# A change to a kernel

A Trainium2 kernel in raw Bass. Each change is traced through the code before it is run; then its result is given, and at the end why.

## The inputs

From the reference program:

~~~python
kernel_name = 'mk_adaln_d2_jaxref_r4_3f2461'
~~~

The reference program's inputs, by name, type and shape:

~~~text
L0_attn_query: float32 [8, 512, 256]
L0_attn_W_Q: float32 [16, 256, 1]
L0_attn_W_K: float32 [16, 256, 1]
L0_attn_W_V: float32 [16, 256, 64]
L0_attn_W_O: float32 [256, 64, 16]
L0_ffn_router_w: float32 [256, 4]
L0_ffn_router_b: float32 [4]
L0_ffn_w1: float32 [4, 256, 1024]
L0_ffn_w3: float32 [4, 256, 1024]
L0_ffn_w2: float32 [4, 1024, 256]
L0_c: float32 [8, 256]
L0_wmod: float32 [256, 1536]
L1_attn_w_qkvw: float32 [256, 1024]
L1_attn_w_out: float32 [256, 256]
L1_ffn_Wr: float32 [256, 8]
L1_ffn_br: float32 [8]
L1_ffn_W1: float32 [8, 256, 1024]
L1_ffn_W2: float32 [8, 1024, 256]
L1_c: float32 [8, 256]
L1_wmod: float32 [256, 1536]
~~~

## The kernel

This version passes the check below. Parts that the changes do not touch are left out, as marked.

~~~python
import math
import concourse.bass as bass
from concourse import mybir
fp32 = mybir.dt.float32
i32 = mybir.dt.int32
f16 = mybir.dt.float16
ALU = mybir.AluOpType
ACT = mybir.ActivationFunctionType
AX = mybir.AxisListType
B, S, D = 8, 512, 256
T = B * S
NT = T // 128
PI = math.pi
BIGW = 39680
class Sem:
    def __init__(self, sem):
        self.sem, self.n = sem, 0
    def up(self, by):
        self.n += by
        return (self, self.n)
class Queue:
    def __init__(self, name):
        self.name, self.items, self.done, self.seen = name, [], None, {}
    def wait(self, *tokens):
        most = {}
        def collect(ts):
            for t in ts:
                if isinstance(t, list):
                    collect(t)
                elif t is not None:
                    most[t[0]] = max(most.get(t[0], 0), t[1])
        collect(tokens)
        for sem, n in most.items():
            if self.seen.get(sem, 0) < n:
                self.seen[sem] = n
                self.items.append(lambda e, s=sem.sem, n=n: e.wait_ge(s, n))
    def __call__(self, f, *after, mark=True):
        self.wait(*after)
        if not mark:
            self.items.append(f)
            return None
        t = self.done.up(1)
        self.items.append(lambda e, f=f, s=t[0].sem: f(e).then_inc(s, 1))
        return t
    def dma(self, sem, out, in_, *after):
        self.wait(*after)
        t = sem.up(16)
        self.items.append(lambda e: e.dma_start(out, in_).then_inc(sem.sem, 16))
        return t
    def scatter(self, sem, out, idx, in_, *after):
        self.wait(*after)
        t = sem.up(16)
        self.items.append(lambda e: e.indirect_dma_start(
            out, bass.IndirectOffsetOnAxis(idx, 0), in_, None).then_inc(sem.sem, 16))
        return t
    def gather(self, sem, out, in_, idx, *after):
        self.wait(*after)
        t = sem.up(16)
        self.items.append(lambda e: e.indirect_dma_start(
            out, None, in_, bass.IndirectOffsetOnAxis(idx, 0)).then_inc(sem.sem, 16))
        return t
    def play(self, e):
        for f in self.items:
            f(e)
class Ring:
    def __init__(self, bufs):
        self.bufs, self.free, self.i = bufs, [[] for _ in bufs], -1
    def next(self):
        self.i = (self.i + 1) % len(self.bufs)
        free, self.free[self.i] = self.free[self.i], []
        return self.bufs[self.i], free, self.free[self.i]
def program(nc, x_in, wqk_in, wv_in, wo_in, rw_in, rb_in, w1_in, w3_in, w2_in, c0_in, m0_in,
# ... lines 73 to 75 left out
    with ctx:
        def sb(name, shape, dt=fp32):
            return ctx.enter_context(nc.sbuf_tensor(name, shape, dt))
        def sem(name):
            return Sem(ctx.enter_context(nc.semaphore(name)))
        X = sb("X", [128, NT, D])
        BIG = sb("BIG", [128, BIGW])
# ... lines 83 to 90 left out
        MOD = sb("MOD", [8, 2, 6 * D])
# ... lines 92 to 99 left out
        ps = [ctx.enter_context(nc.psum_tensor(f"ps{i}", [128, 512], fp32)) for i in range(8)]
        def dram(name, shape, dt=fp32):
            return nc.dram_tensor(name, shape, dt, kind="Internal").ap()
        def shaped(v, shape):
            if len(shape) == 1:
                return v
            names = "abcdef"[:len(shape)]
            return v.rearrange(f"p ({' '.join(names)}) -> p {' '.join(names)}",
                               **{k: s for k, s in zip(names[1:], shape[1:])})
        def view(off, *shape, dt=None, parts=128):
            n = math.prod(shape)
            words = n // 2 if dt == f16 else n
            assert off + words <= BIGW, (off, shape)
            v = BIG[0:parts, off:off + words]
            return shaped(v.bitcast(dt) if dt is not None else v, shape)
        class Area:
            def __init__(self, start):
                self.at = start
            def __call__(self, *shape, dt=None, parts=128):
                v = view(self.at, *shape, dt=dt, parts=parts)
                n = math.prod(shape)
                self.at += (n + 1) // 2 if dt == f16 else n
                return v
            def ring(self, n, *shape, dt=None):
                return Ring([self(*shape, dt=dt) for _ in range(n)])
            def pair(self, *shape):
                return self(*shape, dt=f16), self(*shape, dt=f16)
            def pairs(self, n, *shape):
                return Ring([self.pair(*shape) for _ in range(n)])
        pe, dve, act, pool, sp = (Queue(n) for n in ("pe", "dve", "act", "pool", "sp"))
        def phase_sems(n):
            for q in (pe, dve, act, pool):
                q.done = sem(f"{q.name}_{n}")
        def now(*queues):
            return [(q.done, q.done.n) for q in (queues or (pe, dve, act, pool)) if q.done.n]
        def mm(out, lhsT, rhs, start, stop, *after, mark=False):
            return pe(lambda e: e.matmul(out, lhsT, rhs, start=start, stop=stop, skip_group_check=True),
                      *after, mark=mark)
        def mm3(out, lhs, rhs, start, stop, *after, mark=False):
            mm(out, lhs[0], rhs[0], start, False, *after)
            mm(out, lhs[0], rhs[1], False, False)
            return mm(out, lhs[1], rhs[0], False, stop, mark=mark)
        def tp(out, in_, *after, mark=False, n=128):
            return pe(lambda e: e.transpose(out, in_, ident[0:n, 0:n]), *after, mark=mark)
        def tp16(out, in_, *after, mark=False):
            return pe(lambda e: e.transpose(out, in_, ident16[:, :]), *after, mark=mark)
        def copy(q, out, in_, *after):
            if q is act:
                return act(lambda e: e.activation(out, in_, ACT.Copy), *after)
            return q(lambda e: e.tensor_copy(out, in_), *after)
        def tt(q, out, a, b, op, *after):
            return q(lambda e: e.tensor_tensor(out, a, b, op), *after)
        def split(pair, src, q_lo, *after):
            h = copy(act, pair[0], src, *after)
            return [h, tt(q_lo, pair[1], src, pair[0], ALU.subtract, h)]
        def bank(i, *shape, dt=None):
            n = math.prod(shape)
            if dt == f16:
                return shaped(ps[i][:, 0:n // 2].bitcast(f16), shape)
            return shaped(ps[i][:, 0:n], shape)
        def bc(ap, axis, n):
            a = ap.unsqueeze(axis)
            shape = list(a.shape)
            shape[axis] = n
            return a.broadcast_to(shape)
        def pipeline(n, stages, begin=0, end=None):
            steps = n + len(stages) - 1
            for t in range(begin, steps if end is None else min(end, steps)):
                for s in reversed(range(len(stages))):
                    if 0 <= t - s < n:
                        stages[s](t - s)
# ... lines 171 to 176 left out
        WM = area(2, 2, 6 * D)
        CS = area(2, D, parts=8)
        cT = area(2, 2, 8)
        GT = area(2, 2, D, parts=8)
# ... lines 181 to 184 left out
        def load_x(i):
            xt.append(sp.dma(l_x[i], X[:, 8 * i:8 * i + 8, :], xv[:, 8 * i:8 * i + 8, :]))
# ... lines 187 to 200 left out
        def affine(ap, cmp, fill, base, pattern, cm, *after):
            return pool(lambda e: e.affine_select(out=ap, in_=ap, compare_op=cmp, fill=fill, base=base,
                                                  pattern=pattern, channel_multiplier=cm), *after)
        def iota(ap, pattern, base=0, cm=0, *after):
            return pool(lambda e: e.iota(ap, pattern, base=base, channel_multiplier=cm,
                                         allow_small_or_imprecise_dtypes=True), *after)
# ... lines 207 to 223 left out
        def mod_columns(l):
            pc = bank(4, 4, 8)
            for blk in range(4):
                for k in range(2):
                    t_m = mm(pc[:, blk, :], WM[:, l, k, 128 * blk:128 * blk + 128], cT[:, l, k, :],
                             k == 0, k == 1, t_cT, t_wm[l], modt, mark=(k == 1))
            yield
            a = copy(dve, modT[:, l, :, :], pc, t_m)
            modt.append(dve(lambda e: e.tensor_scalar(modT[:, l, 2:4, :], modT[:, l, 2:4, :], 1.0, None, ALU.add), a))
        def mod_rows(l, j):
            for k in range(2):
                t_m = mm(ps[1 + j][0:8, :], cT[:, l, k, :], WM[:, l, k, 512 * j:512 * j + 512],
                         k == 0, k == 1, t_cT, t_wm[l], t_row[j], mark=(k == 1))
            yield
            t_row[j] = copy(dve, MOD[:, l, 512 * j:512 * j + 512], ps[1 + j][0:8, :], t_m)
        gview = MOD.rearrange("b l (u v d) -> b l u v d", u=2, v=3)[:, :, :, 2, :]
        cview = MOD.rearrange("b l (u v d) -> b l u v d", u=2, v=3)[:, :, :, 1, :]
        def mod_gates(l):
            g = gview[:, l]
            t1 = dve(lambda e: e.tensor_scalar(GT[:, l], g, -1.0, None, ALU.mult), t_row)
            t1 = tt(dve, GT[:, l], GT[:, l], g, ALU.max, t1)
            t1 = dve(lambda e: e.tensor_scalar(GT[:, l], GT[:, l], 0.25, None, ALU.max), t1)
            t2 = dve(lambda e: e.tensor_scalar(g, g, 0.0, 2.0, ALU.is_ge, ALU.mult), t1)
            t2 = dve(lambda e: e.scalar_tensor_tensor(out=g, in0=g, scalar=-1.0, in1=GT[:, l],
                                                      op0=ALU.add, op1=ALU.mult), t2)
            t_mods.append(dve(lambda e: e.tensor_scalar(cview[:, l], cview[:, l], 1.0, None, ALU.add), t2))
        bn_last = [None] * 4
        def tile_stats(i, *ready):
            r = i % 4
            a = dve(lambda e: e.bn_stats(bnst[:, r, :], X[:, i, :]), bn_last[r], *ready)
            bn_last[r] = dve(lambda e: e.bn_aggr(stat[:, i, :], bnst[:, r, :]), a)
            return bn_last[r]
        def rstd_of(i, j, *ready):
            a = dve(lambda e: e.tensor_scalar(rstd[:, i:j], stat[:, i:j, 1], 1e-5, None, ALU.add), *ready)
            a = act(lambda e: e.activation(rstd[:, i:j], rstd[:, i:j], ACT.Sqrt), a)
            return dve(lambda e: e.reciprocal(rstd[:, i:j], rstd[:, i:j]), a)
        def xnorm(dst, i, *after):
            return dve(lambda e: e.tensor_scalar(dst, X[:, i, :], stat[:, i, 0:1], rstd[:, i:i + 1],
                                                 ALU.subtract, ALU.mult), *after)
        def settled(i, y, t_rstd, n=8):
            a = tile_stats(i, y)
            if i % n == n - 1:
                t_rstd.extend([rstd_of(i + 1 - n, i + 1, a)] * n)
# ... lines 267 to 270 left out
            def first(n):
                xn, free, users = xn_ring.next()
                got[n] = xn, xnorm(xn, tiles[n], t_stats(tiles[n]), free), users
            def second(n):
                xn, a, users = got[n]
                bk, bfree, busers = banks.next()
                for k in range(2):
                    m = tp(bk[:, k * 128:(k + 1) * 128], xn[:, k * 128:(k + 1) * 128], a, bfree, mark=(k == 1))
                users.append(m)
                got[n] = bk, m, busers
# ... lines 281 to 295 left out
            def fourth(n):
                v, a, vusers = got[n]
                hi, lo, src = place(n, v)
                got[n] = hi, lo, src, copy(act, hi, src, a), vusers
            def fifth(n):
                hi, lo, src, a, vusers = got.pop(n)
                a = tt(lo_by[l], lo, src, hi, ALU.subtract, a)
                vusers.append(a)
                ends.append(a)
            return [first, second, third, fourth, fifth]
        def gates(l, which, bk, b, *after):
            return mm(bk[:, 0:256], sel[0:8, b, :], MOD[0:8, l, (2 + 3 * which) * D:(3 + 3 * which) * D],
                      True, True, t_mods[l], t_sel, *after, mark=True)
        def slab_list(l):
            E, ins = ((4, ((w1_in, 2), (w3_in, 2), (w2_in, 8))), (8, ((v1_in, 2), (v2_in, 8))))[l]
            return [(x, n, w[x].rearrange("(k p) n -> p k n", p=128), k) for x in range(E) for n, (w, k) in enumerate(ins)]
        WD = [dram("WD0", [128, 4 * 3 * 4096], f16), dram("WD1", [128, 8 * 2 * 4096], f16)]
# ... lines 313 to 319 left out
            def load(c):
                x, n, src, k, hf = todo[c]
                st, free, users = stage.next()
                got[c] = st, sp.dma(st_sem[c % 2], shaped(st, (k // 2, 2048 // k)),
                                    src[:, hf * k // 2:(hf + 1) * k // 2, :], free), users
# ... lines 325 to 340 left out
        QC = area(NT, 32)
        QS = area(NT, 32)
        TH = area(NT, 32)
        DN = TH[:, 0:16, :].rearrange("p a b -> p (a b)").rearrange("p (t n) -> p t n", n=16)
# ... lines 345 to 348 left out
        YG = area.ring(2, D)
        GB = area(8, D)
# ... lines 351 to 353 left out
        def x_stats(i):
            a = tile_stats(i, xt[i // 8])
            if i % 4 == 3:
                ts.extend([rstd_of(i - 3, i + 1, a)] * 4)
        for i in range(8):
            x_stats(i)
        for _ in mod_columns(0):
            pass
        t_w = []
        def weight(pair, a, b):
            t_w.extend(split([w.rearrange("p a b -> p (a b)") for w in pair], wst[:, a:b], dve, t_lw))
# ... lines 365 to 368 left out
        stages = norm_T(0, lambda n, v: (hTh[:, :, n * 128:(n + 1) * 128], hTl[:, :, n * 128:(n + 1) * 128], v),
                        (xn0, vr0), tr, lambda i: ts[i], range(NT), t_hT)
        qkp = [bank(i, 16, 32) for i in (0, 5)]
        t_qks = []
        def hT_of(i, k):
            return hTh[:, k, i * 128:(i + 1) * 128], hTl[:, k, i * 128:(i + 1) * 128]
        def qk_of(i):
            for k in range(2):
                m = mm3(qkp[i // 16][:, i % 16, :], hT_of(i, k), (Wqk[0][:, k, :], Wqk[1][:, k, :]),
                        k == 0, k == 1, t_hT[i], t_w, t_cT, mark=(k == 1))
            t_qks.append(m)
        grb = Ring([ps[1], ps[2], ps[3]])
        def gate_rows(b):
            bk, bfree, busers = grb.next()
            g = gates(0, 0, bk, b, t_row, bfree)
            yield
            a = copy(dve, GB[:, b, :], bk[:, 0:256], g)
            busers.append(a)
        def later(f, *args):
            yield
            f(*args)
# ... lines 390 to 395 left out
        stages = [stages[0], idle, *stages[1:4], idle, stages[4], idle, qk_of]
# ... lines 397 to 409 left out
        KVF = area.ring(2, 2, 1024)
        KVP = area.pairs(3, 2, 1024)
        cks = view(area.at, 2, 2, NT, 16, dt=f16)
        TM = area.ring(2, 2, 1024)
        HT = area.pairs(2, 8, 128)
# ... lines 415 to 419 left out
        vr.free = [list(modt), list(t_th)]
        tr2 = tr
        t_kv0 = now(pe, dve, act, pool)
        def heads_of(ap, n=8):
            return ap.rearrange("p (h e) -> p h e", e=64)
        def l0_values(i):
# ... lines 426 to 428 left out
            for hf in range(2):
# ... lines 430 to 433 left out
                for j, q in ((0, QC), (1, QS)):
# ... lines 435 to 439 left out
                    users.extend(s_)
                    ends.extend(s_)
            return kvp, ends, pusers
        vals = [l0_values(0)]
# ... lines 444 to 461 left out
        def l0_out(i, hd, t_hd, hd_users):
            ht, hfree, husers = HT.next()
            cp = []
            for q in range(2):
# ... lines 466 to 469 left out
                hd_users.append(a)
                s_ = split([h[:, 4 * q:4 * q + 4, :] for h in ht], bk[:, :].rearrange("p (j n) -> p j n", j=4), dve, a, hfree)
                busers.extend(s_)
                cp.append(s_)
            return ht, cp, husers
        def l0_proj(i, ht, cp, husers):
            bk, bfree, busers = vr.next()
            for j in range(8):
                m = mm3(bk[:, 0:256], [h[:, j, :] for h in ht], [w[:, j, :] for w in Wo],
                        j == 0, j == 7, cp[j // 4], bfree, mark=(j == 7))
            husers.append(m)
            yg, yfree, yusers = YG.next()
            y = tt(dve, yg, bk[:, 0:256], GB[:, i // 4, :], ALU.mult, m, yfree)
            busers.append(y)
            y = tt(dve, X[:, i, :], X[:, i, :], yg, ALU.add, y)
            yusers.append(y)
            return y
        t_x = []
        late = None
        steps = converter(0, stage, halves, pool)
        for i in range(NT):
            kv, ends, kusers = vals[i]
# ... lines 492 to 500 left out
            for j, q in ((0, QC), (1, QS)):
                for hf in range(2):
                    reads.append(tt(dve, heads_of(tm[:, j, hf * 512:hf * 512 + 512]), heads_of(ps[2 * j + hf][:, :]),
                                    bc(q[:, i, 8 * hf:8 * hf + 8], 2, 64), ALU.mult, m, tfree))
            if late is not None:
                got = l0_out(*late)
            if i + 2 < NT:
# ... lines 508 to 512 left out
                        for m2 in range(2):
                            end = j == 1 and hf == 1 and m2 == 1
                            m = mm(ps[2 * j + hf][:, :], atri[:, :], kv[m2][:, j, hf * 512:hf * 512 + 512], False, True,
                                   reads, t_atri, mark=end)
            kusers.append(m)
            t_hd = tt(dve, tm[:, 0], tm[:, 0], tm[:, 1], ALU.add, reads)
            if late is not None:
                settled(late[0], l0_proj(late[0], *got), t_x)
            late = (i, tm[:, 0], t_hd, tusers)
            if 2 <= i < 2 + len(steps):
                steps[i - 2]()
        got = l0_out(*late)
        settled(late[0], l0_proj(late[0], *got), t_x)
        t_conv = [[(s_, s_.n) for s_ in sv_sem]]
        def moe(l, E, CH, w_rt, b_rt, gated, ready, t_x, t_wd, outs, beside, feed=None):
            NS = CH * NT + E - 1
            nslab = 3 if gated else 2
            span = 2 * nslab * 2048
            HB = dram(f"HB{l}", [T, 2 * D], f16)
            YT = dram(f"YT{l}", [(CH * NT + NS) * 128, D])
            area = Area(E * span // 2)
            SL = [area(NT) for c in range(CH)]
            GV = [area(NT) for c in range(CH)]
            ei = area(NS).bitcast(i32)
            gi = area(NS).bitcast(i32)
            yi = area(NS).bitcast(i32)
            base = area.at
            l_r = sem(f"l_r{l}")
            RWf = area(2, E)
            RW = area.pair(2, E)
            RB = area(E)
            sp.dma(l_r, RWf, w_rt.rearrange("(k p) n -> p k n", p=128), ready)
            t_r = sp.dma(l_r, RB, b_rt.unsqueeze(0).broadcast_to([128, E]), ready)
            t_rw = split([w.rearrange("p a b -> p (a b)") for w in RW], RWf.rearrange("p a b -> p (a b)"), dve, t_r, ready)
            LG = area(NT, E)
            HR = area.ring(4, D)
            HP = area.ring(4, 2, D, dt=f16)
            HTR = area.ring(2, 4, 128, dt=f16)
            assert not l or area.at <= 35968
            HBv = HB.rearrange("(t p) d -> p t d", p=128)
            everything = now()
            trb = Ring([ps[6], ps[7]])
            trb.free = [list(everything) for _ in range(2)]
            scb = Ring([ps[4], ps[5]])
            scb.free = [list(everything) for _ in range(2)]
            lgp = bank(0, NT, E)
            l_hb = [sem(f"l_hb{l}_{i}") for i in range(4)]
            l_ew = sem(f"l_ew{l}")
            t_ew = []
            def weights_in(i):
                if l and i >= 20:
                    i = i + 1 if i < 31 else 20
                n = E * span // 32
                t_ew.append(sp.dma(l_ew, BIG16[:, i * n:(i + 1) * n], WD[l][:, i * n:(i + 1) * n], ready, t_wd,
                                   t_feed if i == 20 else None))
            def rows_T(src, *after):
                bk, bfree, busers = trb.next()
                b16 = shaped(bk[:, 0:256].bitcast(f16), (4, 128))
                for k in range(4):
                    m = tp16(b16[:, k, :], src[:, k * 128:(k + 1) * 128], *after, bfree, mark=(k == 3))
                return b16, m, busers
            got, t_lg, t_feed = {}, [], None
            def scale_rows(b):
                sc, sfree, susers = scb.next()
                got[f"sc{b}"] = sc, susers, mm(sc[:, :], sel[0:8, b, :], MOD[0:8, l, 3 * D:5 * D], True, True,
                                               t_mods[l], t_sel, sfree, mark=True)
            def h_rows(i):
                b = i // 4
                if i % 4 == 2 and b < 7:
                    scale_rows(b + 1)
                sc, susers, t_sc = got[f"sc{b}"]
                h, hfree, husers = HR.next()
                a = dve(lambda e: e.scalar_tensor_tensor(out=h, in0=X[:, i, :], scalar=stat[:, i, 0:1], in1=sc[:, 256:512],
                                                         op0=ALU.subtract, op1=ALU.mult), t_x[i], t_sc, hfree, ready)
                a = dve(lambda e: e.scalar_tensor_tensor(out=h, in0=h, scalar=rstd[:, i:i + 1], in1=sc[:, 0:256],
                                                         op0=ALU.mult, op1=ALU.add), a)
                if i % 4 == 3:
                    susers.append(a)
                got[i] = h, a, husers
            def h_split(i):
                h, a, husers = got[i]
                hp, pfree, pusers = HP.next()
                s_ = split((hp[:, 0, :], hp[:, 1, :]), h, pool, a, pfree)
                husers.extend(s_)
                flat = hp.rearrange("p a b -> p (a b)")
                pusers.append(sp.dma(l_hb[i % 4], HBv[:, i, :], flat, s_))
                if l == 0 and i >= 22:
                    weights_in(i - 22)
                if l and i < 19:
                    weights_in(i + 12)
                got[i] = flat, s_, pusers
            def h_turn(i):
                flat, s_, pusers = got[i]
                b16, m, busers = rows_T(flat, s_)
                pusers.append(m)
                got[i] = b16, m, busers
            def h_copy(i):
                b16, m, busers = got[i]
                ht, tfree, tusers = HTR.next()
                a = copy(act, ht, b16, m, tfree)
                busers.append(a)
                got[i] = ht, a, tusers
            def logits(i):
                ht, a, tusers = got.pop(i)
                for k in range(2):
                    m = mm3(lgp[:, i, :], (ht[:, k, :], ht[:, 2 + k, :]), [w[:, k, :] for w in RW], k == 0, k == 1,
                            a, t_rw, everything, mark=(k == 1))
                tusers.append(m)
                t_lg.append(m)
            scale_rows(0)
            stages = [h_rows, lambda i: None, h_split, lambda i: None, h_turn, h_copy, logits]
            if feed:
                for t in range(12):
                    next(feed)
                    weights_in(t)
                for t in range(NT + len(stages) - 1):
                    next(feed, None)
                    pipeline(NT, stages, t, t + 1)
                t_feed = now()
            else:
                pipeline(NT, stages)
                t_feed = None
            for i in range(len(t_ew), 32):
                weights_in(i)
            m = t_lg[-1]
            t_hb = [(s_, s_.n) for s_ in l_hb]
            cur = tt(dve, LG, lgp, bc(RB, 1, NT), ALU.add, m, t_r)
            late_words = area.at
            MX, W3, PR = area(NT), area(NT, E), area(NT, E)
            AL = area(NT, E, dt=f16)
            OH = [area(NT, E) for _ in range(CH)]
            dec = area(E)
            t_io = iota(dec, [[-1, E]], E, 0, ready)
            if CH == 2:
                cur = dve(lambda e: e.tensor_reduce(MX, LG, AX.X, ALU.max), cur)
# ... lines 648 to 651 left out
                cur = tt(dve, PR, PR, bc(MX, 2, E), ALU.mult, cur)
            else:
                cur = act(lambda e: e.activation(PR, LG, ACT.Sigmoid), cur)
            for c in range(CH):
# ... lines 656 to 663 left out
            if CH == 2:
# ... lines 665 to 668 left out
                cur = tt(dve, AL, OH[0], OH[1], ALU.add, cur)
            else:
                cur = copy(dve, AL, OH[0], cur)
            rk, ct = bank(1, NT, E), bank(2, NT, E)
# ... lines 673 to 691 left out
            PS_ = area(NT, E)
# ... lines 693 to 702 left out
            if l:
                dve.wait(now(pe, act, pool), t_hb)
            cmp_ = lap(NS, E)
            cur = tt(dve, cmp_, bc(ends_, 1, NS), bc(it128, 2, E), ALU.is_le, cur, t_it)
# ... lines 707 to 711 left out
            G = 8
# ... lines 713 to 750 left out
            HIN = area.ring(3, 2 * D, dt=f16)
            HTT = area.ring(2, 4, 128, dt=f16)
            UP = area.ring(2, 1024)
            UPT = area.pairs(1 if l else 2, 8, 128)
            YO = area.ring(2, D)
# ... lines 756 to 758 left out
            for q in (act, dve, pe, pool, sp):
                q.wait(everything, t_hb)
            wide = Ring([ps[0], ps[1], ps[2], ps[3]])
            trb = Ring([ps[6], ps[7]])
# ... lines 763 to 766 left out
            def reg(j):
                def f(e):
                    regs.pop(j - 3, None)
                    regs[j] = e.value_load(ei[0:1, j:j + 1], min_val=0, max_val=(E - 1) * span)
                pe.wait(t_ei, t_ew[-1])
                pe.items.append(f)
            def mm_w(out, lhs, j, at, n, start, stop, *after, mark=False):
                for p, (m, w) in enumerate(((0, 0), (0, 1), (1, 0))):
                    r = pe(lambda e, m=m, w=w, p=p: e.matmul(
                        out, lhs[m], BIG16[:, bass.ds(regs[j] + (w * nslab * 2048 + at), n)],
                        start=start and p == 0, stop=stop and p == 2, skip_group_check=True),
                        *after, mark=mark and p == 2)
                return r
            def fetch(j):
                h, hfree, husers = HIN.next()
                return h, pool.gather(l_hi[j % 3], h, HB, gi[:, j:j + 1], t_gi, t_hb, hfree), husers
            def turn(j, h, a, husers):
                b16, m, busers = rows_T2(h, a)
                husers.append(m)
                ht, tfree, tusers = HTT.next()
                a = copy(act, ht, b16, m, tfree)
                busers.append(a)
                return ht, a, tusers
            def rows_T2(src, *after):
                bk, bfree, busers = trb.next()
                b16 = shaped(bk[:, 0:256].bitcast(f16), (4, 128))
                for k in range(4):
                    m = tp16(b16[:, k, :], src[:, k * 128:(k + 1) * 128], *after, bfree, mark=(k == 3))
                return b16, m, busers
# ... lines 796 to 812 left out
            def u_T(u, parts, uusers):
                ut, tfree, tusers = UPT.next()
                cp = []
                for q in range(2):
# ... lines 817 to 820 left out
                    uusers.append(m)
                    s_ = split([h[:, 4 * q:4 * q + 4, :] for h in ut], bk[:, :].rearrange("p (j n) -> p j n", j=4),
                               dve, m, tfree)
                    busers.extend(s_)
                    cp.append(s_)
                return ut, cp, tusers
            def down(j, ut, cp, tusers):
                bk, bfree, busers = yb.next()
                for n in range(8):
                    m = mm_w(bk[:, 0:256], [h[:, n, :] for h in ut], j, (nslab - 1) * 2048 + 256 * n, 256, n == 0, n == 7,
                             cp[n // 4], bfree, mark=(n == 7))
                tusers.append(m)
                y, yfree, yusers = YO.next()
                a = copy(act, y, bk[:, 0:256], m, yfree)
                busers.append(a)
                yusers.append(pool.scatter(l_yo[j % 2], YT, yi[:, j:j + 1], y, a, t_yi))
            fetched = [fetch(0), fetch(1)]
            turned = turn(0, *fetched[0])
            reg(0)
            late = None
            if l == 0:
                steps = converter(1, st_, hv_, pool)
            for j in range(NS):
                ht, t_ht, tusers = turned
# ... lines 845 to 858 left out
                late = (u, (p0, p1), uusers)
                if l == 0 and j % 2 == 0 and j // 2 < len(steps):
                    steps[j // 2]()
            got = u_T(*late)
# ... lines 863 to 865 left out
            YI = area.ring(3, CH, 4, D)
            l_yi = [sem(f"l_yi{l}_{i}") for i in range(3)]
            gb = Ring([ps[3], ps[4], ps[5]])
            everything = now()
            if beside:
                phase_sems(2)
                next(beside)
            YTv = YT[0:CH * T, :].rearrange("(c t p) d -> p c t d", c=CH, p=128)
            got = {}
            def rows_in(g):
                gk, gfree, gusers = gb.next()
                t_g = gates(l, 1, gk, g, gfree, everything)
                y4, yfree, yusers = YI.next()
                for c in range(CH):
                    t_y4 = sp.dma(l_yi[g % 3], y4[:, c], YTv[:, c, 4 * g:4 * g + 4, :], t_ys, yfree, everything)
                got[g] = gk, t_g, gusers, y4, t_y4, yusers
            def combine(i):
                gk, t_g, gusers, y4, t_y4, yusers = got[i // 4]
                y = y4[:, 0, i % 4, :]
                a = act(lambda e: e.activation(y, y, ACT.Copy, scale=GV[0][:, i:i + 1]), t_y4)
                if CH == 2:
                    y2 = y4[:, 1, i % 4, :]
                    a = dve(lambda e: e.scalar_tensor_tensor(
                        out=y, in0=y2, scalar=GV[1][:, i:i + 1], in1=y, op0=ALU.mult, op1=ALU.add), a)
                a = tt(dve, y, y, gk[:, 0:256], ALU.mult, a, t_g)
                if i % 4 == 3:
                    gusers.append(a)
                a = tt(pool if l == 0 or i % 2 else dve, X[:, i, :], X[:, i, :], y, ALU.add, a)
                got[i + 100] = a
                if i % 4 == 3:
                    yusers.append(a)
                if l:
                    finished(i, a)
            def stats_in(i):
                if l == 0:
                    settled(i, got.pop(i + 100), outs)
            for g in range(3):
                rows_in(g)
            for i in range(NT + 1):
                if i < NT:
                    combine(i)
                if i % 4 == 3 and i // 4 + 3 < NT // 4:
                    rows_in(i // 4 + 3)
                if i:
                    stats_in(i - 1)
                if i >= 16 and beside:
                    next(beside)
        l_o = sem("l_o")
        ov = out.rearrange("(t p) d -> p t d", p=128)
        def finished(i, a):
            if i % 4 == 3:
                sp.dma(l_o, ov[:, i - 3:i + 1, :], X[:, i - 3:i + 1, :], a)
        def attention(t_x, before, t_x2):
            area = Area(0)
            HFh, HFl = area.pair(2, 2048)
            QK = area.ring(2, 16, 256)
            PB = area.ring(3, 2, 16, 64)
            Wq, Wu = area.pair(2, 1024), area.pair(2, 256)
            xnr, vr1 = area.ring(3, D), area.ring(3, 2, 128)
            SM = area.ring(4, 2, 16)
            RS = area.ring(1, 16, 16)
            wst = PB.bufs[0].rearrange('p q k f -> p (q k f)').rearrange('p (a b) -> p a b', a=2)
            wsu = PB.bufs[1].rearrange('p q k f -> p (q k f)')[:, 0:512].rearrange('p (a b) -> p a b', a=2)
            assert area.at <= 4 * 3 * 2048
            PV = area.ring(1, 2, 1024)
            ET = area.ring(2, 16, 16, 16)
            DF = area.ring(2, 2, 16, 16)
            OB = area.ring(2, 16, 64)
            xnr2 = Ring(xnr.bufs + [view(area.at + 256 * n, D) for n in range(4)])
            vr2 = Ring(vr1.bufs + [view(area.at + 256 * n, 2, 128) for n in range(4, 11)])
            OI, OIP, OIT = area.ring(4, D), area.ring(2, 2, D, dt=f16), area.ring(2, 4, 128, dt=f16)
            YG, GS = area.ring(2, D), area.ring(2, D)
            before = now()
            l_w1 = sem("l_w1")
            sp.dma(l_w1, wst, qkvw_in.rearrange("(k p) n -> p k n", p=128), before)
            t_w1 = sp.dma(l_w1, wsu, wout_in.rearrange("(k p) n -> p k n", p=128), before)
            for q in (dve, act, pool, pe):
                q.wait(before)
            flat = "p a b -> p (a b)"
            t_wq = split([w.rearrange(flat) for w in Wq], wst.rearrange(flat), pool, t_w1)
            t_wq += split([w.rearrange(flat) for w in Wu], wsu.rearrange(flat), pool, t_w1)
            OW = dram("OW", [T * 4, 64])
            tr = Ring([ps[6], ps[7]])
            qb = Ring([ps[0], ps[1]])
            sb_ = Ring([ps[2], ps[3], ps[4]])
            eb = Ring([ps[5]])
            l_ow = [sem(f"l_ow{i}") for i in range(8)]
            def place(n, v):
                h0, b = 4 * (n // 4), n % 4
                def at(h_):
                    return h_.rearrange("p k (h b t) -> p k h b t", h=16, b=4)[:, :, h0:h0 + 4, b, :]
                return at(HFh), at(HFl), v.rearrange("p k (h t) -> p k h t", h=4)
            t_read = [None] * 16
            def norms(bh):
                ends = []
                tiles = [16 * bh + 4 * (n % 4) + n // 4 for n in range(16)]
                return ends, norm_T(1, place, ((xnr, vr1), (xnr2, vr2))[bh], tr, lambda i: t_x[i], tiles, ends)
            def project(buf, h, ci, t_h):
                qk, free, t_cp = buf
                bk, bfree, busers = qb.next()
                for k in range(2):
                    m = mm3(bk[:, 0:256], (HFh[:, k, 128 * h:128 * h + 128], HFl[:, k, 128 * h:128 * h + 128]),
                            [w[:, k, 256 * ci:256 * ci + 256] for w in Wq], k == 0, k == 1,
                            t_h, bfree, t_wq, mark=(k == 1))
                a = copy(act, qk[:, h, :], bk[:, 0:256], m, free)
                busers.append(a)
                t_cp.append(a)
                t_read[h] = m
            def scores(qk, t_cp, q2, by=(pool, pool)):
                pb, pfree, pusers = PB.next()
                ms = []
                for q in range(2):
                    ms.append(tt(by[q], pb[:, q], bc(qk[:, 2 * q2 + q, 0:64], 1, 16), qk[:, :, 64:128], ALU.mult,
                                 t_cp, pfree, t_wq))
                bk, bfree, busers = sb_.next()
                pv = pb.rearrange("p q k (f d) -> p (q k f) d", d=4)
                for d in range(4):
                    m = mm(bk[:, :], ident[:, :], pv[:, :, d], d == 0, d == 3, ms, bfree, mark=(d == 3))
                pusers.append(m)
                return bk, m, busers
            def soft(et, efree, q2, bk, m, busers):
                s4 = bk[:, :].rearrange("p (q k f) -> p q k f", q=2, k=16)
                sm, sfree, susers = SM.next()
                df, dfree, dusers = DF.next()
                a = dve(lambda e: e.tensor_reduce(sm, s4.rearrange("p q k f -> p q f k"), AX.X, ALU.max), m, sfree)
                a = tt(dve, df, s4, bc(sm, 2, 16), ALU.subtract, a, dfree)
                busers.append(a)
                susers.append(a)
                a = act(lambda e: e.activation(et[:, :, 2 * q2:2 * q2 + 2, :].rearrange("p k q f -> p q k f"), df,
                                               ACT.Exp, scale=0.5), a, efree)
                dusers.append(a)
                return a
            def values(qk, q2, ob, ofree, et, a, by=(dve, dve)):
                pv, pfree, pusers = PV.next()
                ms = []
                for q in range(2):
                    ms.append(tt(by[q], pv[:, q].rearrange("p (f d k) -> p f d k", f=16, d=4),
                                 bc(et[:, :, 2 * q2 + q, :].rearrange("p k f -> p f k"), 2, 4),
                                 qk[:, :, 128:192].rearrange("p k (f d) -> p f d k", d=4), ALU.mult, a, pfree))
                o2 = ob[:, 2 * q2:2 * q2 + 2, :]
                r = dve(lambda e: e.tensor_reduce(o2, pv.rearrange("p q (n k) -> p (q n) k", k=16), AX.X, ALU.add), ms, ofree)
                pusers.append(r)
                return r, ms
            def totals(et, a):
                bk, bfree, busers = eb.next()
                for k in range(16):
                    m = mm(bk[:, 0:256], ident[:, :], et[:, k].rearrange("p q f -> p (q f)"), k == 0, k == 15,
                           a, bfree, mark=(k == 15))
                return bk, m, busers
            def finish(c, qk, qusers, ob, ousers, r, bk, m, busers):
                bh, ci = c // 4, c % 4
                rs, rfree, rusers = RS.next()
# ... lines 1018 to 1020 left out
                rusers.append(a)
                a = tt(dve, ob, ob, qk[:, :, 192:256], ALU.mult, a)
                qusers.append(a)
                for b in range(4):
# ... lines 1025 to 1030 left out
            def rs4(ob):
                return ob.rearrange("p q (f d) -> p q f d", d=4)
# ... lines 1033 to 1035 left out
            def w_load(i):
                oi, free, users = OI.next()
                got[i] = oi, sp.dma(l_oi[i % 4], oi, OWv[i], stored[i], free), users
            def w_split(i):
                oi, a, users = got[i]
                op_, pfree, pusers = OIP.next()
                s_ = split((op_[:, 0, :], op_[:, 1, :]), oi, pool, a, pfree)
                users.extend(s_)
                got[i] = op_.rearrange("p a b -> p (a b)"), s_, pusers
            def w_turn(i):
                fl, s_, pusers = got[i]
                bk, bfree, busers = tr.next()
                b16 = shaped(bk[:, 0:256].bitcast(f16), (4, 128))
                for k in range(4):
                    m = tp16(b16[:, k, :], fl[:, k * 128:(k + 1) * 128], s_, bfree, mark=(k == 3))
                pusers.append(m)
                got[i] = b16, m, busers
            def w_copy(i):
                b16, m, busers = got[i]
                ot, tfree, tusers = OIT.next()
                a = copy(act, ot, b16, m, tfree)
                busers.append(a)
                got[i] = ot, a, tusers
            def w_product(i):
                if i % 4 == 0:
                    gk, gfree, gusers = qb.next()
                    gs, sfree, susers = GS.next()
                    a = copy(act, gs, gk[:, 0:256], gates(1, 0, gk, i // 4, gfree), sfree)
                    gusers.append(a)
                    got["g"] = gs, susers, a
                ot, a, tusers = got[i]
                bk, bfree, busers = qb.next()
                for k in range(2):
                    m = mm3(bk[:, 0:256], (ot[:, k, :], ot[:, 2 + k, :]), [w[:, k, :] for w in Wu], k == 0, k == 1,
                            a, bfree, mark=(k == 1))
                tusers.append(m)
                got[i] = bk, m, busers, got["g"]
            def w_add(i):
                bk, m, busers, (gs, susers, t_g) = got.pop(i)
                yg, yfree, yusers = YG.next()
                y = tt(dve, yg, bk[:, 0:256], gs, ALU.mult, m, yfree, t_g)
                busers.append(y)
                if i % 4 == 3:
                    susers.append(y)
                y = tt((pool, dve)[i % 2], X[:, i, :], X[:, i, :], yg, ALU.add, y)
                yusers.append(y)
                got[i] = y
            def w_settle(i):
                settled(i, got.pop(i), t_x2, 4)
            w_stages = [w_load, lambda i: None, w_split, w_turn, w_copy, w_product, w_add, w_settle]
            stored = {}
            ends, stages = norms(0)
            bufs = [(*QK.next(), )]
            bufs[0] = (bufs[0][0], bufs[0][1], [], bufs[0][2])
            stages += [lambda n: None,
                       lambda n: [project(bufs[0][:3], h, 0, ends[0:n + 1]) for h in range(n - 3, n + 1)]
                       if n % 4 == 3 else None]
            for t in range(16 + len(stages) - 1):
                yield
                pipeline(16, stages, t, t + 1)
            everything = now()
            for r in (sb_, eb):
                r.free = [list(everything) for _ in r.bufs]
            for q in (dve, act):
                q.wait(everything)
            chunk, sc, sf = {}, {}, {}
            N = 64
            def do_scores(s_):
                if s_ < N:
                    qk, free, t_cp, qusers = bufs[s_ // 8]
                    sc[s_] = scores(qk, t_cp, s_ % 8, ((dve, dve), (dve, pool), (pool, pool))[min(s_, 2)])
            def do_soft(s_):
                if s_ < N:
                    if s_ % 8 == 0:
                        chunk[s_ // 8] = ET.next()
                    et, efree, eusers = chunk[s_ // 8]
                    sf[s_] = soft(et, efree, s_ % 8, *sc.pop(s_))
            do_scores(0)
            do_scores(1)
            do_soft(0)
            pend = None
            for s_ in range(N):
                c, q2 = s_ // 8, s_ % 8
                qk, free, t_cp, qusers = bufs[c]
                et, efree, eusers = chunk[c]
                if q2 == 0:
                    ob, ofree, ousers = OB.next()
                if c == 2 and q2 == 6:
                    lo_by[1] = dve
                    ends2, stages = norms(1)
                    stages[3] = (lambda f: lambda n: (act.wait(t_read[4 * (n // 4):4 * (n // 4) + 4]), f(n)))(stages[3])
                    idle = lambda n: None
                    stages = [stages[0], idle, stages[1], idle, *stages[2:4], idle, idle, idle, stages[4]]
                def tick(n):
                    if 22 <= s_ < 32:
                        pipeline(16, stages, 4 * (s_ - 22) + n, 4 * (s_ - 22) + n + 1)
                if c < 7:
                    if q2 == 1:
                        nq, nfree, nusers = QK.next()
                        bufs.append((nq, nfree, [], nusers))
                    if c == 3:
                        heads = range(4 * (q2 - 2), 4 * (q2 - 2) + 4) if 2 <= q2 < 6 else ()
                    else:
                        heads = range(3 * (q2 - 1), 3 * (q2 - 1) + 3 + (q2 == 5)) if 1 <= q2 < 6 else ()
                do_scores(s_ + 2)
                if c < 7:
                    for h in heads:
                        project(bufs[c + 1][:3], h, (c + 1) % 4, (ends if c < 3 else ends2)[0:4 * (h // 4) + 4])
                tick(0)
                do_soft(s_ + 1)
                tick(1)
                tick(2)
                r, last = values(qk, q2, ob, ofree, et, sf[s_], (dve, pool if s_ >= 61 else dve))
                tick(3)
                if q2 == 7:
                    tot = totals(et, [sf[8 * c + n] for n in range(8)])
                    eusers.extend([*last, tot[1]])
                    pend = (c, qk, qusers, ob, ousers, r, *tot)
                if q2 == 0 and pend:
                    finish(*pend)
                    pend = None
            finish(*pend)
            everything = now()
            tr = Ring([ps[2]])
            qb = Ring([ps[1], ps[3]])
            for r in (tr, qb):
                r.free = [list(everything) for _ in r.bufs]
            yield True
            for t in range(NT + len(w_stages) - 1):
                pipeline(NT, w_stages, t, t + 1)
                yield
        t_x1 = []
        if phases >= 2:
            before = now()
            phase_sems(1)
            beside = attention(t_x1, None, t_x2 := []) if phases >= 3 else None
            moe(0, 4, 2, rw_in, rb_in, True, before, t_x, t_conv, t_x1, beside)
            t_conv = [[(s_, s_.n) for s_ in sv_sem]]
            t_x = t_x1
        if phases >= 3:
            while next(beside) is None:
                pass
            if phases == 3:
                for _ in beside:
                    pass
            t_x = t_x2
        if phases >= 4:
            before = now()
            phase_sems(3)
            moe(1, 8, 1, wr_in, br_in, False, before, t_x, t_conv, t_out := [], None, beside)
            t_x = t_out
        if phases < 4:
            for i in range(3, NT, 4):
                finished(i, now())
        sp.wait((l_o, l_o.n))
        block = ctx.enter_context(nc.Block())
        block.sync(sp.play)
        block.gpsimd(pool.play)
        block.scalar(act.play)
        block.vector(dve.play)
# ... lines 1196 to 1210 left out
def kernel(**inputs):
    import numpy as np
    import concourse.bacc as bacc
    from concourse.bass_utils import run_bass_kernel_spmd
    nc = bacc.Bacc("TRN2", target_bir_lowering=False, num_devices=1)
    arrays = {f"in_{k}": v for k, v in lay_out(inputs, np).items()}
    args = [nc.dram_tensor(k, v.shape, mybir.dt.from_np(v.dtype), kind="ExternalInput").ap() for k, v in arrays.items()]
    out = nc.dram_tensor("out_0", (T, D), fp32, kind="ExternalOutput").ap()
    program(nc, *args, out)
    r = run_bass_kernel_spmd(nc, [arrays], core_ids=[0])
    return r.results[0]["out_0"].reshape(B, S, D)
~~~

## The check

Each version is built for the chip and then run in the instruction-level simulator with its race detector on. The run must end, and the outputs must be finite and agree with the reference within bounds. A version can fail by a data race, a semaphore race, a deadlock, NaN or inf, wrong values, a read of memory that it has not written, or a refusal by the build. The simulator fills memory that was never written with NaN and refuses most reads of bytes that still belong to an earlier tile.

## Change 1, to the kernel above

~~~diff
--- before.py
+++ after.py
@@ -543,14 +543,14 @@
             RB = area(E)
             sp.dma(l_r, RWf, w_rt.rearrange("(k p) n -> p k n", p=128), ready)
             t_r = sp.dma(l_r, RB, b_rt.unsqueeze(0).broadcast_to([128, E]), ready)
-            t_rw = split([w.rearrange("p a b -> p (a b)") for w in RW], RWf.rearrange("p a b -> p (a b)"), dve, t_r, ready)
+            t_rw = []
             LG = area(NT, E)
             HR = area.ring(4, D)
             HP = area.ring(4, 2, D, dt=f16)
             HTR = area.ring(2, 4, 128, dt=f16)
             assert not l or area.at <= 35968
             HBv = HB.rearrange("(t p) d -> p t d", p=128)
-            everything = now()
+            everything = [*ready, *now()]
             trb = Ring([ps[6], ps[7]])
             trb.free = [list(everything) for _ in range(2)]
             scb = Ring([ps[4], ps[5]])
@@ -578,6 +578,9 @@
                                                t_mods[l], t_sel, sfree, mark=True)
             def h_rows(i):
                 b = i // 4
+                if i == 2:
+                    t_rw.extend(split([w.rearrange("p a b -> p (a b)") for w in RW],
+                                      RWf.rearrange("p a b -> p (a b)"), dve, t_r, ready))
                 if i % 4 == 2 and b < 7:
                     scale_rows(b + 1)
                 sc, susers, t_sc = got[f"sc{b}"]
@@ -910,6 +913,7 @@
                     stats_in(i - 1)
                 if i >= 16 and beside:
                     next(beside)
+                    next(beside)
         l_o = sem("l_o")
         ov = out.rearrange("(t p) d -> p t d", p=128)
         def finished(i, a):
@@ -1090,27 +1094,29 @@
             stages += [lambda n: None,
                        lambda n: [project(bufs[0][:3], h, 0, ends[0:n + 1]) for h in range(n - 3, n + 1)]
                        if n % 4 == 3 else None]
-            for t in range(16 + len(stages) - 1):
-                yield
-                pipeline(16, stages, t, t + 1)
-            everything = now()
-            for r in (sb_, eb):
-                r.free = [list(everything) for _ in r.bufs]
-            for q in (dve, act):
-                q.wait(everything)
             chunk, sc, sf = {}, {}, {}
             N = 64
             def do_scores(s_):
                 if s_ < N:
                     qk, free, t_cp, qusers = bufs[s_ // 8]
-                    sc[s_] = scores(qk, t_cp, s_ % 8, ((dve, dve), (dve, pool), (pool, pool))[min(s_, 2)])
+                    sc[s_] = scores(qk, t_cp, s_ % 8, (dve if s_ == 1 else pool, pool))
             def do_soft(s_):
                 if s_ < N:
                     if s_ % 8 == 0:
                         chunk[s_ // 8] = ET.next()
                     et, efree, eusers = chunk[s_ // 8]
                     sf[s_] = soft(et, efree, s_ % 8, *sc.pop(s_))
-            do_scores(0)
+            for t in range(35):
+                yield
+                pipeline(16, stages, t, t + 1)
+                if t == 16 + len(stages):
+                    do_scores(0)
+            everything = now()
+            for r in (sb_, eb):
+                for n in range(r is sb_, len(r.bufs)):
+                    r.free[n].extend(everything)
+            for q in (dve, act):
+                q.wait(everything)
             do_scores(1)
             do_soft(0)
             pend = None
~~~

### Trace

1. The hunks, in order.
- Hunk 1: `t_rw` starts as an empty list; `everything` in `moe` gains the `ready` tokens.
- Hunk 2: the `split` of `RWf` into `RW` (ACT copy, DVE subtract) moves into `h_rows` at `i == 2`.
- Hunk 3: the combine loop calls `next(beside)` twice per trip for `i >= 16`.
- Hunk 4: the attention prologue runs 35 trips; `do_scores(0)` moves inside it (PB slot 0, `ps[2]`, QK slot 0), on `(pool, pool)`; `everything` is added to `sb_` slots 1 and 2 and to `eb` slot 0, no longer to `sb_` slot 0.

2. Is `RW` written before `logits` reads it? `logits` is stage 6, so `logits(0)` is traced at t = 6, and `h_rows(2)` at t = 2. By then `t_rw` holds both tokens. `mm3(..., a, t_rw, everything, ...)` collects the list at call time, so PE waits for both halves. The split keeps `t_r, ready`; `t_r` is `l_r` at 32, both loads. The ACT copy is queued at t = 2 behind `h_split(0)` (reverse stage order), whose inputs come from `h_rows(0)`, and nothing in the split waits on a later instruction, so no cycle forms. Closed.

3. What `everything` loses. Before, `now()` came after the split, whose ACT token implied `ready`. For l = 0, `phase_sems(1)` has just made fresh semaphores with n = 0, so `now()` is empty; `[*ready, *now()]` supplies the old-phase tokens directly. `trb.free`, `scb.free` and `logits` therefore still wait on all of phase 0. Each token is a `(Sem, n)` pair inside a list, which `collect` accepts. What drops out is the split itself and the `l_r` loads, which touch `RWf`, `RB` and `RW` only. The later `q.wait(everything, t_hb)` precedes reuse of memory by `HIN` and the rest; the area offsets there are in left-out lines. `RW` readers on PE and the split precede the routing chain through `t_lg`.

4. Counting yields. `beside` is set only for l = 0. One `next` after `phase_sems(2)` stops at the yield of t = 0. Trips i = 16 to 32 number 17, giving 34 calls; with the first, 35 calls, the last stopping at the yield of t = 34 after running t = 0 to 33. `range(35)` has exactly 35 yields. The following `while next(beside) is None` runs t = 34, the main loop and reaches `yield True`. No `StopIteration`, and the code after the loop still starts after the whole combine loop.

5. Timing of the norm pipeline. `stages` is five plus two, 7, so steps = 22 and `pipeline` does work for t = 0 to 21; `min(end, steps)` makes t ≥ 22 empty. Trip i runs t = 2(i−16) and 2(i−16)+1. `first(n)` needs `t_x[tile]` for tiles 0 to 15. `settled` extends `t_x1` by 8 at tiles 7 and 15; `stats_in(15)` runs at i = 16 before the first `next`. All sixteen entries exist. Doubling the pace leaves the order among the stages unchanged, so the rings `xnr`, `vr1`, `tr`, `qb` see the same sequence.

6. When `do_scores(0)` is traced. The condition is t == 23, which is the second call of trip i = 16 + 11 = 27. The last `project` ran at t = 21 (n = 15), so `t_cp` holds all 16 copies. `scores` waits on `t_cp, pfree, t_wq`; `t_wq` covers the aliasing of PB slot 0 with `wst`, since it holds the tokens of both halves of that split. `do_scores` and `do_soft` are now defined before the loop, and `bufs` exists already.

7. The bank. `sb_ = Ring([ps[2], ps[3], ps[4]])` starts at `i = -1`; the first `next` gives slot 0, `ps[2]`, with an empty `bfree`. Does anything else use `ps[2]` during the combine loop? `gb` is `ps[3], ps[4], ps[5]`, `tr` is `ps[6], ps[7]`, `qb` is `ps[0], ps[1]`. None. The last users of `ps[2]` before this are the `wide` ring in the expert loop. Those are closed by `for q in (dve, act, pool, pe): q.wait(before)` in `attention`. One question remains: `before = now()` is evaluated on the first `next`, after `phase_sems(2)`, so it is empty. The closing line is then elsewhere: `rows_in` calls `gates(l, 1, gk, g, gfree, everything)` with `everything` taken before `phase_sems(2)`, and that wait sits on the PE queue before any score matmul. PE thus waits for all ACT and DVE reads of the `wide` banks. Closed there.

8. The empty `before` raises a second question: who orders the Pool write to PB slot 0 against earlier users of those bytes? Attention's `Area(0)` begins QK at 4096 words, QK takes 8192, so PB slot 0 lies at 12288 to 14336, under the assert limit of 24576 words, the expert-weight region read by PE in `mm_w`. The Pool multiply waits on `t_cp`, ACT copies that wait on `project` matmuls, which stand behind the PE wait for `everything`; that list includes PE's own final token. The `wst` load into the same bytes is issued on SP with an empty `before`, ahead of `rows_in`; what SP waited for earlier is partly in left-out lines and unchanged by the diff. `YI` lies above that region, so the combine loop does not touch PB.

9. The free lists. `next` in step 7 replaced `free[0]` by the new list `busers`, which `soft` fills later. The new code skips slot 0 through `range(True, 3)`, that is n = 1, 2, and extends in place, so `busers` stays attached. For `eb`, `range(False, 1)` gives n = 0, `ps[5]`. `do_scores(1)` takes `ps[3]`, `do_scores(2)` `ps[4]`, both after `everything`, which covers the `gb` readers up to `combine(31)`. `do_scores(3)` takes `ps[2]` after the subtract of `do_soft(0)`, traced earlier.

10. Engines and cycles. `scores(0)` runs on Pool with SBUF operands `qk` and `pb` only; the Trainium skill page "PSUM — Partial Sum Buffer" bars GpSimd from PSUM alone. The two Pool writes `pb[:, 0]` and `pb[:, 1]` are disjoint, and the matmuls wait on `ms`. For s_ = 1 the pair stays `(dve, pool)`, from 2 on `(pool, pool)`, as before. On Pool the multiplies sit between combine adds of tiles 27 and 28; they wait only on instructions traced earlier, as does every wait in this single trace order, so no deadlock. The four matmuls form one group with `start` at d = 0 in a bank no other group uses. ET, SM and DF, of which ET may overlap `YI`, are written only by `soft`, after `dve` and `act` wait on `everything`.

11. Weighing. No fault follows from the printed lines; `norm_T` is partly left out, but its call order is unchanged. The riskiest new access is the early write of `ps[2]` with no `bfree`, closed by the `everything` wait that `gates` in `rows_in` puts on PE. The version should pass.

Verdict before the run: it passes the check (chance of passing: 85 in 100).

### Result

The version passed the check.

## Why change 1 passed

A near version failed with a data race:

~~~text
PsumBankConflict: PSUM bank conflict (core 0): DVE READ(ps5) and the earlier PE WRITE(ps5) both use PSUM bank 5, partitions 0-31, and nothing orders them: the earlier instruction is PE instruction #2254 and engine DVE is only synchronized with PE instructions through #2252.
Prior Instruction I-12397 :  PE Matmult out=[dt.float32@ps5_set:[[512, 128], [1, 512]]] in=[dt.float32@MOD_set+768:[[3072, 8], [1, 512]], dt.float32@sel_set+128:[[1024, 8], [1, 128]]] start_tensor_calc=True stop_tensor_calc=True tile_size=(32, 128) tile_position=(0, 0)  update:S[pe_1]++1
[cut]
~~~

From that version to this one:

~~~diff
--- before.py
+++ after.py
@@ -551,5 +551,5 @@
             assert not l or area.at <= 35968
             HBv = HB.rearrange("(t p) d -> p t d", p=128)
-            everything = now()
+            everything = [*ready, *now()]
             trb = Ring([ps[6], ps[7]])
             trb.free = [list(everything) for _ in range(2)]
~~~

The place that could most easily have broken is `everything` in `moe`. `phase_sems` has just made fresh semaphores with count 0, so `now()` holds only what is traced after it. In the original kernel the `split` stood before `now()`, and its tokens came after `ready`. That ordered the first PSUM writes behind the previous phase. With the split moved into `h_rows`, `now()` is empty, and `everything = [*ready, *now()]` restores the waits.

The near version kept `everything = now()`, so `scb.free` was empty. Its message names the matmul of `scale_rows(1)` for l = 0: output `ps5`, `MOD_set+768` (`3 * D`), `sel_set+128` (b = 1), semaphore `pe_1`. With `sfree` empty it waits only on `t_mods[l], t_sel`, so PE runs ahead of DVE.

The DVE read is cut from the message. It is likely the `tt(dve, yg, bk[:, 0:256], ...)` of the last `l0_proj`: DVE is synchronized through #2252, and `scale_rows(0)` would fit between that and #2254. The banks of `vr` are not printed.

The rule comes from the message and agrees with the Trainium skill page "PSUM — Partial Sum Buffer": two engines on one bank and quadrant need a semaphore between them. Neither version was run on the chip.

The trace in hindsight. Step 7 first says that `q.wait(before)` in `attention` closes the earlier users of `ps[2]`. That sentence is false, since `before` is empty after `phase_sems(2)`, and the step itself replaces it with the `everything` wait in `rows_in`. Step 3 decided it: it saw that `now()` is empty after `phase_sems(1)` and that `ready` supplies the waits for `scb.free` and `trb.free`. The near run shows this line was a real risk, though step 11 named the early `ps[2]` write as the riskiest.

Step 8 rested on left-out lines for the SP order of the `wst` load and for the position of `YI`. Step 3 rested on them for the later area offsets, and step 5 for `norm_T`. The pass settles these doubts for the simulated run only.

To carry over. When an instruction is moved from before a snapshot such as `now()` to after it, check which waits the snapshot carried only through that instruction's tokens. Right after fresh semaphores the snapshot can be empty, which leaves the first PSUM writes unordered against the previous phase unless another wait covers them.
